# A change to a kernel

A Trainium2 kernel in raw Bass. Each change is traced through the code before it is run; then its result is given, and at the end why.

## The inputs

From the reference program:

~~~python
kernel_name = 'mk_seq_preln_d1_jaxref_r4_23bb2a'
~~~

The reference program's inputs, by name, type and shape:

~~~text
L0_attn_x: float32 [8, 512, 256]
L0_attn_Wq: float32 [256, 256]
L0_attn_bq: float32 [256]
L0_attn_Wk: float32 [256, 256]
L0_attn_bk: float32 [256]
L0_attn_Wv: float32 [256, 256]
L0_attn_bv: float32 [256]
L0_attn_Wo: float32 [256, 256]
L0_attn_bo: float32 [256]
L0_ffn_router_w: float32 [256, 8]
L0_ffn_router_b: float32 [8]
L0_ffn_w_c_fc: float32 [8, 256, 1024]
L0_ffn_b_c_fc: float32 [8, 1, 1024]
L0_ffn_w_gate: float32 [8, 256, 1024]
L0_ffn_b_gate: float32 [8, 1, 1024]
L0_ffn_w_c_proj: float32 [8, 1024, 256]
L0_ffn_b_c_proj: float32 [8, 1, 256]
~~~

## The kernel

This version passes the check below. Parts that the changes do not touch are left out, as marked.

~~~python
import concourse.bass as bass
from concourse import mybir
from contextlib import ExitStack
import numpy as np
F32 = mybir.dt.float32
F32R = mybir.dt.float32r
BF16 = mybir.dt.bfloat16
I32 = mybir.dt.int32
ALU = mybir.AluOpType
ACT = mybir.ActivationFunctionType
AXX = mybir.AxisListType.X
P = 128
BATCH, T, C = 8, 512, 256
TT = T // P
CK = C // P
HEADS, DH = 16, 16
GH = 4
# ... lines 18 to 20 left out
MROW = ZROW + 1
ROWS = MROW + 1
SLOTS = 8
FILLS = 12
E, K, HID = 8, 2, 1024
CAP = int(1.2 * K * T // E)
EROWS = BATCH * CAP
NSLOT = E * EROWS
HK = HID // P
EPS = 1e-5
MASKED = -1e30
RSQRT_MAGIC = float(0x5F3759DF)
# ... lines 33 to 35 left out
FIRST_LO_AT = {"dve": ((8, 0, 3), 0), "pool": ((8, 0, 3), 1)}
SECOND_BANK = ((8, 2, 6), (8, 3, 2), (9, 0, 2))
LATE_FROM = (2, 2)
COS, SIN = 0, T
IDENT = 2 * T
CAUSAL = IDENT + P
# ... lines 42 to 48 stand in the diff
    eng.wait_ge(sem, n)
def wait_apart(eng, sem, n, passed):
    wait(eng, sem, n)
    if not isinstance(n, int):
        eng.sem_inc(passed, 1)
def there(b, first, last):
    return not isinstance(b, int) or first <= b <= last
def product3(nc, out, pairs):
    terms = [(w[0], x[0]) for w, x in pairs] + [(w[1], x[0]) for w, x in pairs] + [(w[0], x[1]) for w, x in pairs]
    for i, (w, x) in enumerate(terms):
        last = nc.tensor.matmul(out, w, x, start=(i == 0), stop=(i == len(terms) - 1))
    return last
class Region:
    def __init__(self, nc, place):
        self.nc, (self.at, self.end) = nc, place
    def skip(self, size):
        self.at += size
    def take(self, name, shape, dt=F32):
        offset = self.at
        self.at += int(np.prod(shape[1:])) * (2 if dt == BF16 else 4)
        assert self.at <= self.end
        return self.nc.alloc_sbuf_tensor_at(name, shape, dt, offset=offset, align_bytes=4)[:]
def set_apart(nc, ctx, name, size):
    place = nc.sbuf_base, nc.sbuf_base + size
    ctx.enter_context(nc.sbuf_tensor(name, [P, size // 4], F32))
    assert nc.sbuf_base == place[1]
    return place
def attention_phase(nc, d, rt, block, outer):
    ctx = ExitStack()
    with ctx:
        def sb(name, shape, dt=F32):
            return ctx.enter_context(nc.sbuf_tensor(name, shape, dt))
        def sem(name):
            rt[name] = outer.enter_context(nc.semaphore(name))
            return rt[name]
        early, late, kept = (Region(nc, rt[name]) for name in ("early", "late", "kept"))
        rope_table = early.take("rope_table", [P, 2 * T])
        cos, sin = rope_table[:, COS:COS + T], rope_table[:, SIN:SIN + T]
        consts = kept.take("consts_sb", [P, NCONST - 2 * T])
# ... lines 88 to 93 stand in the diff
        tri_bf = kept.take("tri_bf", [P, P], BF16)
        ones_bf = kept.take("ones_bf", [P, P], BF16)
        zeros = early.take("zeros", [P, NSLOT * C // P // FILLS])
        wq = [early.take(f"wq_{part}", [P, CK, C], F32R) for part in ("hi", "lo")]
        wk = [early.take(f"wk_{part}", [P, CK, C], F32R) for part in ("hi", "lo")]
        wv = [early.take(f"wv_{part}", [P, CK, C], F32R) for part in ("hi", "lo")]
        wr = kept.take("wr", [P, CK, 32])
        bqk = sb("bqk", [P, 4])
        bv_all = sb("bv_all", [P, C])
        bo_all = kept.take("bo_all", [P, C])
        rb_all = kept.take("rb_all", [P, E])
        attn = late.take("attn", [P, TT, C])
        attnT = late.take("attnT", [P, CK, T])
        xr = late.take("xr", [P, TT, C])
        pv_sb = late.take("pv_sb", [P, T])
        wo = late.take("wo", [P, CK, C])
        hT = late.take("hT", [P, CK, T])
        x1 = late.take("x1", [P, TT, C])
        raw_q, raw_k = (late.take(f"raw_{side}", [P, CK, C]) for side in "qk")
        raw_v = Region(nc, (late.at, late.end)).take("raw_v", [P, CK, C])
        hn = Region(nc, (late.at - 4 * CK * C * 2, late.end)).take("hn", [P, 2, TT, C])
        x_in = early.take("x_in", [P, TT, C])
        stats1 = sb("stats1", [P, TT, 6])
        mv1 = sb("mv1", [P, TT, 2])
        rs1 = sb("rs1", [P, 3, TT])
        xn = early.take("xn", [P, TT, C])
        xnT = [early.take(f"xnT_{part}", [P, CK, T], F32R) for part in ("hi", "lo")]
        qk_b = early.take("qk_b", [P, 2, T])
# ... lines 122 to 149 left out
        ps = rt["ps"]
# ... lines 151 to 183 left out
        PIECES = {
# ... lines 185 to 224 left out
        def last_piece(b, g, u):
# ... lines 226 to 228 left out
            at = keys.index((g, u))
            for back in range(1, 2 * len(keys)):
# ... lines 231 to 233 left out
                kind, n = PIECES[gg, uu]
# ... lines 235 to 260 left out
        def _(sp):
            def load_x(b):
                wait(sp, xn_done, b)
                sp.dma_start(x_in[:], d["x"][bass.ts(b, T), :].rearrange("(t p) c -> p t c", p=P)).then_inc(ld_x, 16)
# ... lines 265 to 273 left out
            def load_first_stack(n):
                sp.wait_ge(st_first[n], 16)
                for i in range(2):
# ... lines 277 to 279 left out
                    rows = (qst, kst)[n][2 * DH * i:2 * DH * (i + 1), 0].rearrange("r h t -> r (h t)").bitcast(F32)
                    sp.dma_start(rows, (q, k)[n]).then_inc(ld_stack[0], 16)
            def load_stack(b, g):
# ... lines 283 to 285 left out
                for i in range(2):
# ... lines 287 to 289 left out
                    for stack, src in ((qst, q), (kst, k)):
                        rows = stack[2 * DH * i:2 * DH * (i + 1), g].rearrange("r h t -> r (h t)").bitcast(F32)
                        sp.dma_start(rows, src).then_inc(ld_stack[g], 16)
# ... lines 293 to 324 left out
            sp.dma_start(consts[:], d["consts"][:, 2 * T:]).then_inc(ld_const, 16)
            for i, (w_sb, name) in enumerate(((raw_q, "wqT"), (raw_k, "wkT"), (raw_v, "wvT"))):
                if i == 2:
                    sp.dma_start(rope_table, d["consts"][:, 0:2 * T]).then_inc(ld_w, 16)
# ... lines 329 to 349 left out
        def _(pe):
            mm = nc.tensor.matmul
# ... lines 352 to 364 left out
            def mask2(u):
                j = u // 2
                at = P * j - min(P * j, T - 2 * P)
# ... lines 368 to 373 left out
            def pass1(b, g, u):
# ... lines 375 to 378 left out
                for hh, bank in enumerate(scores1(u, width)):
                    h = 2 * pr + hh
                    last = mm(bank, qst[0:MROW, g, h, bass.ts(i, P)], kst[0:MROW, g, h, 0:width],
                              start=False, stop=True, skip_group_check=True)
                last.then_inc(p1_done, 1)
            def pass2(t, g, u):
# ... lines 385 to 388 left out
                if u >= PAIRED:
                    for hh in range(2):
                        last = mm(in_pairs(banks2(u)[0])[:, hh, :], kst[0:ROWS, g, 2 * pr + hh, bass.ts(j, P)], qst[0:ROWS, g, 2 * pr + hh, q0:T],
                                  start=False, stop=True, skip_group_check=True)
                    last.then_inc(p2_done, 1)
# ... lines 394 to 398 left out
            def pv(t, bt, g, j):
# ... lines 400 to 404 left out
                for h in range(GH):
                    last = mm(pvb[32 * h:32 * h + DH + 1, P * j:T], v_sb[:, bt % 2, j, GH * g + h, :], probs[:, j % 2, h, P * j:T],
                              start=(j == 0), stop=(j == TT - 1))
                last.then_inc(pv_done, 1)
            def turn(dst, src_of, n):
                for k in range(n):
                    last = nc.tensor.transpose(dst[:, bass.ts(k, P)], src_of(k), ident)
                return last
            def piece(b, g, u):
                kind, n = PIECES[g, u]
# ... lines 415 to 424 left out
                elif kind == "A":
                    wait(pe, pv_out, s - 2)
                    turn(misc, lambda k: pv_sb[:, bass.ts(k, P)], TT).then_inc(atT_done, 1)
                elif kind == "X":
                    wait(pe, xn_done, b + 2)
                    turn(misc, lambda k: xn[:, k, bass.ts(n, P)], TT).then_inc(xT_done, 1)
# ... lines 431 to 434 left out
                elif kind == "V":
                    for k in range(2):
                        last = product3(nc, misc[:, bass.ts(k, C)],
                                       [([x[:, c, bass.ts(2 * n + k, P)] for x in xnT], [w[:, c, :] for w in wv])
                                        for c in range(CK)])
                    last.then_inc(v_done, 1)
                elif kind == "T":
                    wait(pe, at_out, 4 * b)
                    turn(misc, lambda k: attn[:, k, bass.ts(n, P)], TT).then_inc(oT_done, 1)
                elif kind == "O":
                    wait(pe, oT_out, 2 * b)
                    for k in range(2):
                        for c in range(CK):
                            last = mm(misc[:, bass.ts(k, C)], attnT[:, c, bass.ts(2 * n + k, P)], wo[:, c, :],
                                      start=(c == 0), stop=(c == CK - 1))
                    last.then_inc(o_done, 1)
                elif kind == "H":
                    wait(pe, h_done, b - 1)
                    turn(misc, lambda k: hn[:, b % 2, k, bass.ts(n, P)], TT).then_inc(hT_done, 1)
                elif kind == "L":
                    wait(pe, hT_out, 2 * (b - 1))
                    for c in range(CK):
                        for k in range(TT):
                            last = mm(misc[32 * k:32 * k + 32, 0:P], wr[:, c, :], hT[:, c, bass.ts(k, P)],
                                      start=(c == 0), stop=(c == CK - 1))
                    last.then_inc(lt_done, 1)
# ... lines 461 to 463 left out
                elif kind == "F":
# ... lines 465 to 473 left out
                    for j in range(TT):
                        last = mm(out[:, :, 1, :], ones_bf[:],
                                  onehot_bf[:, j, 0:1, :].to_broadcast([P, TT, E]), start=False, stop=(j == TT - 1))
                    last.then_inc(pf_done, 1)
            def body(b):
                for g in range(4):
                    s = 4 * b + g
                    for u in range(SLOTS):
                        if (g, u) not in before_late(b):
                            continue
                        first, second = there(b, 0, 7), not isinstance(b, int) or 0 <= s - 2 <= 31
# ... lines 485 to 518 left out
        def _(act):
            A = nc.scalar.activation
            def exps(t, u):
                j, pr = u // 2, u % 2
                q0 = min(P * j, T - 2 * P)
                if u >= PAIRED:
# ... lines 525 to 527 left out
                    A(probs[:, j % 2, 2 * pr:2 * pr + 2, P * j:T],
                      in_pairs(banks2(u)[0])[:, :, P * j - q0:T - q0], ACT.Exp,
                      scale=float(DH) ** -0.5).then_inc(exp_done, 1)
                    return
                for hh in range(2):
# ... lines 533 to 535 left out
                    A(probs[:, j % 2, 2 * pr + hh, P * j:T], ps[:, banks2(u)[hh], P * j - q0:T - q0], ACT.Exp,
                      scale=float(DH) ** -0.5).then_inc(exp_done, 1)
# ... lines 538 to 583 left out
            for n in range(CK):
                act.dma_start(bqk[:, n:n + 1], d["bq"][bass.ts(n, P)].rearrange("(p a) -> p a", a=1)).then_inc(ld_w, 16)
# ... lines 586 to 591 left out
            act.dma_start(wr[:, :, 0:E], d["wr"].rearrange("(k p) n -> p k n", p=P)).then_inc(ld_w, 16)
# ... lines 593 to 615 left out
        def _(dve):
            V = nc.vector
            count = [0]
            def settle(steps_per_body, b, k, ins):
                ins.then_inc(dve_step, 1)
# ... lines 621 to 627 left out
            def layer_stats(chain, src, stats, mv, done):
                for k in range(TT):
                    ins = V.bn_stats(stats[:, k, :], src[:, k, :])
# ... lines 631 to 633 left out
                for k in range(TT):
                    ins = V.bn_aggr(mv[:, k, :], stats[:, k, :])
                ins.then_inc(done, 1)
            def normalise(dst, src, mv, rs, done):
                for k in range(TT):
                    ins = V.tensor_scalar(dst[:, k, :], src[:, k, :], mv[:, k, 0:1], rs[:, 1, k:k + 1],
                                          ALU.subtract, ALU.mult)
                ins.then_inc(done, 1)
            def root(chain, mv, rs, done):
# ... lines 643 to 645 left out
                for it in range(3):
                    chain(V.tensor_tensor(a, y, y, ALU.mult))
                    chain(V.scalar_tensor_tensor(a, a, -0.5, v, ALU.mult, ALU.mult))
                    ins = V.scalar_tensor_tensor(y, a, 1.5, y, ALU.add, ALU.mult)
                    if it < 2:
                        chain(ins)
                ins.then_inc(done, 1)
# ... lines 653 to 659 left out
            def route(chain, b, part):
                if part == 0:
                    wait(dve, lg_done, b - 1)
                    V.tensor_tensor(logits[:], misc[:, 0:P].rearrange("p (t r) -> p t r", t=TT)[:, :, 0:E],
                                    rb_all[:].unsqueeze(1).to_broadcast([P, TT, E]), ALU.add).then_inc(lg_out, 1)
# ... lines 665 to 672 left out
                V.tensor_tensor(dlt[:], top[:, 1, :], top[:, 0, :], ALU.subtract).then_inc(dlt_done, 1)
# ... lines 674 to 680 left out
            def slots(chain, b, part):
                if part == 0:
                    wait(dve, pf_done, b - 1)
                    V.tensor_tensor(posm[:], misc[:, 0:TT * K * E].rearrange("p (t k e) -> p t k e", t=TT, k=K),
                                    onehot[:], ALU.mult).then_inc(pf_out, 1)
# ... lines 686 to 697 left out
            def body_slot(chain, b, g, u):
                s = 4 * b + g
                if u == 4 and piece_there(b, g, "A"):
                    at = misc.rearrange("p (t h r) -> p t h r", t=TT, h=GH)
# ... lines 702 to 706 left out
                    V.tensor_tensor(attn[:, :, g3 * GH * DH:(g3 + 1) * GH * DH].rearrange("p t (h r) -> p t h r", h=GH),
                                    at[:, :, :, 0:DH], rden[:].unsqueeze(3).to_broadcast([P, TT, GH, DH]),
                                    ALU.mult).then_inc(at_out, 1)
# ... lines 710 to 715 left out
                if (g, u - 1) in V_AT and there(b, -1, 6):
# ... lines 717 to 719 left out
                    V.tensor_tensor(v_sb[:, (b + 1) % 2, 2 * n:2 * n + 2, :, 0:DH],
                                    bank_of(b, g, u - 1).rearrange("p (k h r) -> p k h r", k=2, h=HEADS),
                                    bv_all[:].rearrange("p (a h r) -> p a h r", a=1, h=HEADS).to_broadcast([P, 2, HEADS, DH]),
                                    ALU.add).then_inc(v_out, 1)
                if (g, u) in ((3, 2), (3, 3)) and piece_there(b, g, "O"):
# ... lines 725 to 728 left out
                    V.tensor_tensor(x1[:, 2 * n:2 * n + 2, :], bank_of(b, g, 1 + n).rearrange("p (k c) -> p k c", k=2),
                                    xr[:, 2 * n:2 * n + 2, :], ALU.add).then_inc(o_out, 1)
# ... lines 731 to 753 left out
                if (g, u) in ((1, 3), (1, 6), (2, 0), (2, 5)) and there(b, -1, 6):
# ... lines 755 to 758 left out
                    V.tensor_tensor(rope_s[:, n % 2, :], rope_s[:, n % 2, :], sin, ALU.mult).then_inc(sin_done, 1)
# ... lines 760 to 795 left out
            def split_lo(i):
                raw_w, w = ((raw_q, wq), (raw_k, wk), (raw_v, wv))[i]
                dve.wait_ge(w_high, i + 1)
                V.tensor_tensor(w[1], raw_w, w[0].bitcast(F32), ALU.subtract).then_inc(w_split, 1)
# ... lines 800 to 806 left out
            V.tensor_copy(causal_bf[:], consts[:, CAUSAL - 2 * T:CAUSAL - 2 * T + P]).then_inc(made, 1)
            V.tensor_copy(later_bf[:], consts[:, LATER - 2 * T:LATER - 2 * T + P]).then_inc(made, 1)
            V.tensor_copy(tri_bf[:], consts[:, TRI - 2 * T:TRI - 2 * T + P]).then_inc(made, 1)
# ... lines 810 to 834 left out
        def _(pool):
            G = nc.gpsimd
            def rsqrt(before, mv, rs, done, newton_step):
                k = [0]
                def step(ins):
                    k[0] += 1
                    ins.then_inc(newton_step, 1)
# ... lines 842 to 851 left out
                G.tensor_tensor(y, y, a, ALU.mult).then_inc(done, 1)
            NEWTON = 13
            def body_slot(b, g, u):
# ... lines 855 to 863 left out
                if (g, u - 1) in Q_AT and there(b, -1, 6):
# ... lines 865 to 867 left out
                    G.tensor_tensor(rope_c[:, n % 2, :], qk_b[:, n % 2, :], cos, ALU.mult).then_inc(cos_done, 1)
                first = isinstance(b, int) and b == -1
                if (g, u) in ((1, 5), (2, 2)) and first:
# ... lines 871 to 873 left out
                    G.tensor_tensor(hilo[:, n, 1, :], rope_s[:, n % 2, :], hilo[:, n, 0, :].bitcast(F32),
                                    ALU.subtract).then_inc(hilo_done, 1)
                if (g, u) in ((1, 5), (2, 0), (2, 2), (2, 7)) and not first and there(b, 0, 6):
# ... lines 877 to 882 left out
                    G.tensor_tensor(hilo[:, n, 1, :], rope_s[:, n % 2, :], hilo[:, n, 0, :].bitcast(F32),
                                    ALU.subtract).then_inc(hilo_done, 1)
# ... lines 885 to 900 left out
            def fill(n):
                flat = rt["tok"].rearrange("n c -> (n c)").rearrange("(p x) -> p x", p=P)
                pool.wait_ge(z_ready, 1)
                pool.dma_start(flat[:, bass.ts(n, zeros.shape[1])], zeros[:]).then_inc(st_zero, 16)
# ... lines 905 to 911 left out
            pool.dma_start(kst[ZROW:ROWS].rearrange("r g h t -> r (g h t)"),
                          d["rows"][1:2].bitcast(F32R).to_broadcast([2, NG * GH * T])).then_inc(ld_ones, 16)
            pool.dma_start(qst[ZROW:MROW].rearrange("r g h t -> r (g h t)"), d["rows"][0:1].bitcast(F32R))\
                .then_inc(ld_ones, 16)
            G.memset(zeros[:], 0.0).then_inc(z_ready, 1)
# ... lines 917 to 928 left out
def constants():
# ... lines 930 to 934 left out
    table = np.zeros((P, NCONST), np.float32)
    table[:, COS:COS + T] = np.cos(ang)
    table[:, SIN:SIN + T] = np.sin(ang) * np.where(dim % 2 == 0, -1.0, 1.0)[:, None]
    table[:, IDENT:IDENT + P] = np.eye(P)
    table[:, CAUSAL:CAUSAL + P] = np.where(r[None, :] > r[:, None], MASKED, 0.0)
# ... lines 940 to 945 stand in the diff
        rt[name] = outer.enter_context(nc.semaphore(name))
        return rt[name]
    region = Region(nc, rt["early"])
    raw = rt["raw"] = region.take("raw", [P, 2, 2 * HID])
    w0 = rt["w0"] = [[region.take(f"w{kind}0_{part}", [P, 2 * HID], F32R) for kind in "fgp"] for part in ("hi", "lo")]
# ... lines 951 to 953 left out
    def load_weights(sp, e, j, epar):
        src = d[("wf", "wg", "wp")[j]][e].rearrange("(k p) n -> p k n", p=P)
        dst = raw[:, (3 * epar + j) % 2, :].rearrange("p (k n) -> p k n", k=src.shape[1])
        sp.dma_start(dst, src).then_inc(ld_raw[(3 * epar + j) % 2], 16)
# ... lines 958 to 973 left out
    def split_first_lo(eng, ops, j):
        eng.wait_ge(w_half, j + 1)
        ops.tensor_tensor(w0[1][j], raw[:, j % 2, :], w0[0][j].bitcast(F32), ALU.subtract).then_inc(w_lo_done[j], 1)
# ... lines 977 to 979 left out
    rt.update(load_weights=load_weights, load_first_weights=load_first_weights,
              split_first_hi=split_first_hi, split_first_lo=split_first_lo)
# ... lines 982 to 992 left out
def expert_phase(nc, d, rt, block):
    FULL = 3 * P
    BLK = ((0, FULL), (FULL, FULL), (2 * FULL, EROWS - 2 * FULL))
    WMAX = BLK[2][1]
    RING = 12
    NT = tuple(-(-w // P) for _, w in BLK)
    TB = (0, NT[0], NT[0] + NT[1])
    NTE = sum(NT)
    OB = 5
    WP = 2 * HID // 8
    ctx = ExitStack()
    with ctx:
        def sb(name, shape, dt=F32):
            return ctx.enter_context(nc.sbuf_tensor(name, shape, dt))
        def sem(name):
            return ctx.enter_context(nc.semaphore(name))
# ... lines 1009 to 1012 left out
        b_fc, b_gate, rows = rt["b_fc"], rt["b_gate"], rt["rows"]
        b_proj = sb("b_proj", [P, 2, C])
        xh = sb("xh", [P, 2, CK, WMAX], F32R)
        xl = sb("xl", [P, 2, CK, WMAX], F32R)
        ah = sb("ah", [P, RING, WMAX], F32R)
        al = sb("al", [P, RING, WMAX], F32R)
        fc = sb("fc", [P, 2, WMAX])
        gated = sb("gated", [P, 2, WMAX])
        hid = sb("hid", [P, 2, WMAX])
        o_sb = sb("o_sb", [P, OB, C])
        ps = rt["ps"]
        FC, GATE, TURN, PROJ = 0, 2, 4, 6
# ... lines 1025 to 1028 left out
        st_o = [sem(f"st_o{i}") for i in range(OB)]
        w_split, w_ready = sem("w_slice"), rt["w_ready"]
        turned, xh_done, xl_done = sem("turned"), sem("xh_done"), sem("xl_done")
        fc_done, gate_done, fc_out, gated_done = sem("fc_done"), sem("gate_done"), sem("fc_out"), sem("gated_done")
        hid_done, ah_done, al_done = sem("hid_done"), sem("ah_done"), sem("al_done")
        LAST = E - 1
        NB = TT * K
        def in_batches(tile):
            return [tile.rearrange("p (i t c) -> p i t c", i=2, t=TT)[:, i] for i in range(2)]
        got = [half for kind in range(2) for w_ in (w_hi, w_lo) for half in in_batches(w_[0][kind][:].bitcast(F32))]
        got_late = [half for w_ in (w_hi, w_lo) for half in in_batches(w_[0][2][:].bitcast(F32))]
        spent = Region(nc, rt["early"])
        spent.skip(4 * 2 * 2 * HID)
        y_rows = [raw[:, 0, :], raw[:, 1, :], spent.take("y_spent0", [P, 2 * HID])]
# ... lines 1043 to 1049 stand in the diff
        part = sb("part", [P, BATCH * TT])
        slot_w = sb("slot_w", [P, 2, BATCH * TT])
        sorted_rows, sort_step = sem("sorted_rows"), sem("sort_step")
# ... lines 1053 to 1072 stand in the diff
            return 3 * half + (3 * par + j) // 2
        def nth_rows(half, par, n):
            return 3 * half + (3 * par + n) // 2
        def real(e):
            return not isinstance(e, int) or 0 <= e < E
        def experts(eng, body):
            body(0, 0)
            with eng.Fori(0, E // 2 - 1) as i:
                body(i, 1)
                body(i + 1, 0)
            body(E // 2 - 1, 1)
        def tiles(n):
            return [(k, min(P, BLK[n][1] - P * k)) for k in range(NT[n])]
        def side(par, n):
            return (3 * par + n) % 2
        def slots_at(name, e, off, size):
            return rt[name][bass.ds(e * EROWS + off, size), :]
        def turns(e, n, hc, at, late_at):
            if isinstance(e, int) and (e, n) == (0, 1):
                return (0, 1) if hc == late_at else ()
            return ((hc - at) // 2,) if hc in (at, at + 2) and real(step_of(e, n + 1)[0]) else ()
        def late_slots(engine, e, c):
            if isinstance(e, int) and e == 0:
                for at in LATE_SLOTS[engine].get(c, ()):
                    rt["late_slot"][engine](*at)
        @block.sync
        def _(sp):
# ... lines 1100 to 1107 left out
            def load_bias(e, epar):
                sp.dma_start(b_proj[:, epar, :], d["bp"][e].to_broadcast([P, C])).then_inc(ld_bp[epar], 16)
            def store(e, n):
                for k, size in tiles(n):
                    q = TB[n] + k
                    wait(sp, tile_out, NTE * e + q + 1)
                    sp.dma_start(slots_at("o", e, BLK[n][0] + P * k, size), o_sb[0:size, q % OB, :]).then_inc(st_o[q % OB], 16)
            def body(half, par):
                e = 2 * half + par
                for n in range(3):
                    e2, n2 = step_of(e, n + 1)
                    last_rows = isinstance(e, int) and (e, n) == (0, 1)
                    if real(e2) and not last_rows:
                        if not (isinstance(e, int) and 3 * e + n < 1):
                            sp.wait_ge(turned, 2 * (3 * e + n))
# ... lines 1123 to 1128 left out
                        store(e0, n0)
                    late_slots("sp", e, 8 * n + HK - 1)
                    if last_rows:
                        sp.wait_ge(turned, 2)
                        for landed in rt["st_tok"]:
                            sp.wait_ge(landed, 16 * NB * BATCH // 2)
# ... lines 1135 to 1140 stand in the diff
                sp.wait_ge(landed, 16 * NB * (2 - i))
            load_rows(0, 0, 0)
            sp.wait_ge(rt["pv_done"], 4 * NG * BATCH)
            for landed in rt["st_tok"]:
                sp.wait_ge(landed, 16 * NB * (BATCH // 2 - 1))
            load_bias(0, 0)
            experts(sp, body)
            store(LAST, 2)
            for stored in st_o:
                sp.wait_ge(stored, 16 * NTE // OB * E)
            sp.wait_ge(st_y, 16 * (BATCH + BATCH - FINE))
            sp.wait_ge(rt["st_x1"], 16 * BATCH)
        @block.tensor
        def _(pe):
            mm = nc.tensor.matmul
            def turn(e, half, epar, n, c):
# ... lines 1157 to 1163 left out
                for k, size in tiles(n):
                    last = nc.tensor.transpose(ps[:, TURN + c, P * k:P * k + size], rows[0:size, par, k, bass.ts(c, P)],
                                               ident[0:size, 0:size])
                last.then_inc(turned, 1)
# ... lines 1168 to 1181 left out
            def project(e, n, par):
# ... lines 1183 to 1187 left out
                for k, size in tiles(n):
                    q = TB[n] + k
                    if not (isinstance(e, int) and NTE * e + q < 2):
                        pe.wait_ge(tile_out, NTE * e + q - 1)
# ... lines 1192 to 1196 left out
                    if at_end and k == 0:
                        for hc in range(HK):
                            pe.wait_ge(al_done, 8 * (3 * e + n) + hc + 1)
                            for i, (a_, w_) in enumerate(((0, wh), (0, wl), (1, wh))):
                                last = mm(ps[0:size, PROJ + q % 2, 0:C], a[hc][a_], w_[:, hc, :],
                                          start=(hc == 0 and i == 0), stop=(hc == HK - 1 and i == 2))
                        last.then_inc(proj_done, 1)
                        continue
                    product3(nc, ps[0:size, PROJ + q % 2, 0:C],
# ... lines 1206 to 1217 left out
                            turn(e2, half2, par2, n2, c)
                        late_slots("pe", e, 8 * n + hc)
            pe.wait_ge(ld_once, 16 * 2)
            turn(0, 0, 0, 0, 0)
            late_slots("pe", 0, -2)
            turn(0, 0, 0, 0, 1)
# ... lines 1224 to 1229 stand in the diff
            src = ps[:, TURN + c, 0:width]
            if high:
                eng.wait_ge(turned, k + 1)
                nc.scalar.activation(xh[:, par, c, 0:width], src, ACT.Copy).then_inc(xh_done, 1)
            else:
                eng.wait_ge(xh_done, k + 1)
                nc.vector.tensor_tensor(xl[:, par, c, 0:width], src, xh[:, par, c, 0:width].bitcast(F32), ALU.subtract)\
                    .then_inc(xl_done, 1)
        @block.scalar
        def _(act):
            A = nc.scalar.activation
            def silu(e, n, hc):
# ... lines 1242 to 1245 left out
                width = BLK[n][1]
                act.wait_ge(gated_done, u + 1)
# ... lines 1248 to 1250 left out
            def batch_rows(name, b):
                return name[bass.ts(b, T), :].rearrange("(t p) c -> p t c", p=P)
            def load_y(b):
                if b == 0:
                    act.wait_ge(w_ready, 3 * E)
                    act.wait_ge(rt["st_x1"], 16 * BATCH)
                if b >= BATCH // 2:
# ... lines 1258 to 1270 stand in the diff
                    width = BLK[n][1]
                    for hc in range(HK):
                        u = 8 * (3 * e + n) + hc
                        if isinstance(e, int) and e == LAST and (n, hc) in LOAD_Y_AT:
                            load_y(LOAD_Y_AT.index((n, hc)))
                        if isinstance(e, int) and e == LAST and (n, hc) in STORE_Y_AT:
                            store_y(STORE_Y_AT.index((n, hc)))
                        wait_apart(act, fc_done, u + 1, act_passed)
                        if not (isinstance(e, int) and u < 2):
                            wait_apart(act, gated_done, u - 1, act_passed)
                        A(fc[:, hc % 2, 0:width], ps[:, FC + hc % 2, 0:width], ACT.Identity,
                          bias=b_fc[:, e, hc:hc + 1]).then_inc(fc_out, 1)
# ... lines 1283 to 1286 left out
                        late_slots("act", e, 8 * n + hc)
            late_slots("act", 0, -2)
            act.wait_ge(ld_once, 16 * 2)
            for c in range(CK):
                split_in(act, 0, 0, 0, c, True)
# ... lines 1292 to 1299 stand in the diff
            def hid_hi(e, n, hc):
                u = 8 * (3 * e + n) + hc
                if isinstance(e, int) and u < 0:
                    return
                e, n, hc = (e, n, hc) if hc >= 0 else (*step_of(e, n - 1), HK - 1)
                gone = NTE * e + (TB[n] if hc >= RING - HK else (-NT[2], 0, TB[1])[n])
                if not (isinstance(gone, int) and gone <= 0):
                    dve.wait_ge(proj_done, gone)
                width = BLK[n][1]
                dve.wait_ge(hid_done, u + 1)
                V.tensor_copy(ah[:, (8 * n + hc) % RING, 0:width], hid[:, hc % 2, 0:width]).then_inc(ah_done, 1)
            def hid_lo(n, hc):
                u = 8 * (3 * LAST + n) + hc
                n, hc = (n, hc) if hc >= 0 else (n - 1, HK - 1)
                width, at = BLK[n][1], (8 * n + hc) % RING
                dve.wait_ge(ah_done, u + 1)
                dve.wait_ge(al_done, u)
                V.tensor_tensor(al[:, at, 0:width], hid[:, hc % 2, 0:width], ah[:, at, 0:width].bitcast(F32),
                                ALU.subtract).then_inc(al_done, 1)
            def sort_entries(step):
                slot, prob = (rt[name][:].rearrange("p (n k) -> p k n", k=K) for name in ("slot", "prob"))
                if step > 0:
                    dve.wait_ge(sort_step, step)
                if step == 0:
# ... lines 1324 to 1329 stand in the diff
                    V.tensor_scalar(in_turn[:, 0], in_turn[:, 1], -1.0, 1.0, ALU.mult, ALU.add).then_inc(sort_step, 1)
                elif step in (3, 5):
                    k = (step - 3) // 2
                    V.tensor_tensor(share[:, k], prob[:, 0], in_turn[:, k], ALU.mult)
                    V.tensor_tensor(part[:], prob[:, 1], in_turn[:, 1 - k], ALU.mult).then_inc(sort_step, 1)
                elif step in (4, 6):
# ... lines 1336 to 1360 stand in the diff
                for k, size in tiles(n):
                    for b, kind in COMBINE_AT.get((e, n, k), ()) if isinstance(e, int) else ():
                        combine(b, kind)
                    q = TB[n] + k
                    dve.wait_ge(proj_done, NTE * e + q + 1)
                    if not (isinstance(e, int) and NTE * e + q < OB):
                        dve.wait_ge(st_o[q % OB], 16 * (NTE // OB * e + q // OB))
                    V.tensor_tensor(o_sb[0:size, q % OB, :], ps[0:size, PROJ + q % 2, 0:C], b_proj[0:size, par, :],
                                    ALU.add).then_inc(tile_out, 1)
            def body(half, par):
                e = 2 * half + par
                for n in range(3):
                    width = BLK[n][1]
                    for hc in range(HK):
                        u = 8 * (3 * e + n) + hc
                        dve.wait_ge(gate_done, u + 1)
                        dve.wait_ge(fc_out, u + 1)
                        if not (isinstance(e, int) and u < 2):
                            dve.wait_ge(hid_done, u - 1)
                        V.scalar_tensor_tensor(gated[:, hc % 2, 0:width], ps[:, GATE + hc % 2, 0:width],
                                               b_gate[:, e, hc:hc + 1], fc[:, hc % 2, 0:width],
                                               ALU.add, ALU.mult).then_inc(gated_done, 1)
                        hid_hi(e, n, hc - 1)
                        if isinstance(e, int) and e == LAST and 8 * n + hc > 0:
                            hid_lo(n, hc - 1)
                        if isinstance(e, int) and (e, n) == (0, 2):
                            sort_entries(hc)
                        e0, n0 = step_of(e, n - 1)
                        if hc == 2 and real(e0):
# ... lines 1390 to 1395 stand in the diff
                        late_slots("dve", e, 8 * n + hc)
            late_slots("dve", 0, -2)
            for c in range(CK):
                split_in(dve, 0, 0, 0, c, False)
            rt["split_first_lo"](dve, V, 2)
            late_slots("dve", 0, -1)
            experts(dve, body)
# ... lines 1403 to 1410 stand in the diff
            def hid_lo(e, n, hc):
                u = 8 * (3 * e + n) + hc
                if isinstance(e, int) and u < 0:
                    return
                n, hc = (n, hc) if hc >= 0 else ((n - 1) % 3, HK - 1)
                width, at = BLK[n][1], (8 * n + hc) % RING
                pool.wait_ge(ah_done, u + 1)
                G.tensor_tensor(al[:, at, 0:width], hid[:, hc % 2, 0:width], ah[:, at, 0:width].bitcast(F32),
                                ALU.subtract).then_inc(al_done, 1)
            def body(half, par):
# ... lines 1421 to 1424 left out
                for n in range(3):
                    for hc in range(HK):
                        ahead = real(e + 1)
                        cols = slice(WP * hc, WP * (hc + 1))
                        src = raw[:, (3 * (1 - par) + n) % 2, cols]
                        if ahead:
# ... lines 1431 to 1440 left out
                            if hc == 0:
# ... lines 1442 to 1444 left out
                                if n == 2 and not (isinstance(e, int) and e < 1):
                                    pool.wait_ge(proj_done, NTE * e)
# ... lines 1447 to 1451 left out
                        if ahead:
                            pool.wait_ge(w_split, 8 * (3 * e + n) + hc + 1)
                            ins = G.tensor_tensor(w_lo[1 - par][n][:, cols], src,
                                                  w_hi[1 - par][n][:, cols].bitcast(F32), ALU.subtract)
                            if hc == HK - 1:
                                ins.then_inc(w_ready, 1)
                        late_slots("pool", e, 8 * n + hc)
            def stored(e, b):
                for q in range(NTE):
                    n = max(n for n in range(3) if TB[n] <= q)
                    first_row = BLK[n][0] + P * (q - TB[n])
                    if b * CAP <= first_row < (b + 1) * CAP:
                        pool.wait_ge(st_o[q % OB], 16 * (NTE // OB * e + q // OB + 1))
            def gather(b, k):
                e = LAST - 1 + k
                stored(e, b)
                buf = got_late[b % len(got_late)] if k else got[b]
                if k == 1 and b == 0:
                    pool.wait_ge(proj_done, NTE * LAST)
                if k == 1 and b >= len(got_late):
                    pool.wait_ge(summed, b - len(got_late) + 1)
                there_now = e * EROWS + (b + 1) * CAP
                for t in range(TT):
                    col = b * TT + t
                    G.indirect_dma_start(
                        out=buf[:, t, :], out_offset=None, in_=rt["o"][0:there_now],
# ... lines 1478 to 1492 stand in the diff
        def dram(name, shape):
            return nc.dram_tensor(name, shape, F32, kind="Internal").ap()
        rt = {
            "qk": dram("qk_parts", [BATCH, 2, 2, C, T]),
# ... lines 1497 to 1502 stand in the diff
            "late": set_apart(nc, ctx, "late", 4 * 4 * 2 * HID),
            "kept": set_apart(nc, ctx, "kept", 4 * 1536),
            "ps": ctx.enter_context(nc.psum_tensor("ps", [P, 8, T], F32)),
            "rows": ctx.enter_context(nc.sbuf_tensor("rows", [P, 2, 4, C], F32)),
            "b_fc": ctx.enter_context(nc.sbuf_tensor("b_fc", [P, E, HK], F32)),
            "b_gate": ctx.enter_context(nc.sbuf_tensor("b_gate", [P, E, HK], F32)),
# ... lines 1509 to 1514 left out
def kernel(**inputs):
# ... lines 1516 to 1523 left out
    arrays = {
        "x": attn("x").reshape(BATCH * T, C),
# ... lines 1526 to 1544 left out
~~~

## The check

Each version is built for the chip and then run in the instruction-level simulator with its race detector on. The run must end, and the outputs must be finite and agree with the reference within bounds. A version can fail by a data race, a semaphore race, a deadlock, NaN or inf, wrong values, a read of memory that it has not written, or a refusal by the build. The simulator fills memory that was never written with NaN and refuses most reads of bytes that still belong to an earlier tile. The race detector takes semaphore waits and drains, with what follows from them, as order. Queue order serves between TensorE's matmuls and transposes, except in the row-tile case below; on another engine it does not order a compute instruction's write after an earlier compute instruction's read, whatever the distance. It also counts as data races, when nothing orders them, two engines on one PSUM bank and 32-partition quadrant, reads included; two matmuls from different row tiles of one tiling mode into one bank and quadrant; and two Pool instructions in which different Q7 cores both read or both write the same 16 partitions, the cores being counted from each operand's start partition. A wait on an engine's compute instruction covers its earlier compute instructions. Most reads of SBUF or PSUM bytes last written under another tensor's name are refused, padding included.

## Change 1, to the kernel above

~~~diff
--- before.py
+++ after.py
@@ -42,7 +42,8 @@
 LATER = CAUSAL + P
 TRI = LATER + P
 RANK = TRI + P
-NCONST = RANK + E
+INDEX = RANK + E
+NCONST = INDEX + 1
 def wait(eng, sem, n):
     if isinstance(n, int) and n <= 0:
         return
@@ -88,6 +89,7 @@
         ident = consts[:, IDENT - 2 * T:IDENT - 2 * T + P]
         rank = consts[:, RANK - 2 * T:RANK - 2 * T + E]
         rt["ident"] = ident
+        rt["index"] = consts[:, INDEX - 2 * T:INDEX - 2 * T + 1]
         ident_bf = sb("ident_bf", [P, P], BF16)
         causal_bf = sb("causal_bf", [P, P], BF16)
         later_bf = sb("later_bf", [P, P], BF16)
@@ -940,6 +942,7 @@
     table[:, LATER:LATER + P] = np.where(r[:, None] > r[None, :], MASKED, 0.0)
     table[:, TRI:TRI + P] = r[:, None] < r[None, :]
     table[:, RANK:RANK + E] = E - np.arange(E)
+    table[:, INDEX] = r
     return table
 def first_weights(nc, d, rt, outer):
     def sem(name):
@@ -1043,7 +1046,19 @@
         spent.skip(2 * 4 * 2 * HID)
         y_rows.append(spent.take("y_spent1", [P, 2 * HID]))
         y = [half for tile in y_rows for half in in_batches(tile)]
-        FINE = 5
+        FINE, PICKED = 5, 6
+        spent = Region(nc, rt["early"])
+        spent.skip(4 * 2 * 2 * HID + 4 * 2 * HID)
+        select = spent.take("select", [P, 4, T])
+        spent.skip(2 * 4 * 2 * HID)
+        ahead_rows = spent.take("ahead_rows", [P, 2, TT, C])
+        wanted = rows[:, 0].rearrange("p k c -> p (k c)")
+        high_f = sb("high_f", [P, 2 * TT])
+        def tiles_of(b):
+            return range((b * CAP - BLK[2][0]) // P, ((b + 1) * CAP - 1 - BLK[2][0]) // P + 1)
+        PICKS = [(b, k) for b in range(PICKED, BATCH) for k in tiles_of(b)]
+        def picked_out(b, t):
+            return ps[:, t // 2, bass.ts(t % 2, C)] if b == PICKED else ps[:, 2 + t, 0:C]
         row_of = sb("row_of", [P, 2, BATCH * TT], I32)
         share = sb("share", [P, 2, BATCH * TT])
         in_turn = sb("in_turn", [P, 2, BATCH * TT])
@@ -1053,20 +1068,27 @@
         got_low, got_high = ([sem(f"got_{kind}{b}") for b in range(n)] for kind, n in (("low", BATCH), ("high", FINE)))
         ld_y = [sem(f"ld_y{i}") for i in range(BATCH // 2)]
         st_y = sem("st_y")
-        summed, low_sum, half_sum = sem("summed"), sem("low_sum"), sem("half_sum")
-        got_row = [[sem(f"got_row{b}_{i}") for i in range(TT)] for b in range(FINE, BATCH)]
+        summed, low_sum = sem("summed"), sem("low_sum")
+        half_sum = [sem(f"half_sum{b}") for b in range(FINE, BATCH)]
+        got_row = [[sem(f"got_row{b}_{i}") for i in range(TT)] for b in range(FINE, PICKED)]
+        got_ahead = [sem(f"got_ahead{i}") for i in range(2)]
+        st_wanted, ld_wanted, select_done, cleared = sem("st_wanted"), sem("ld_wanted"), sem("select_done"), sem("cleared")
+        pick_done, ahead_sum = sem("pick_done"), sem("ahead_sum")
         proj_done, tile_out = sem("proj_done"), sem("tile_out")
         act_passed, pool_passed = sem("act_passed"), sem("pool_passed_e")
         LOAD_Y_AT = ((0, 0), (0, 1), (0, 2), (0, 3), (0, 4), (0, 5), (0, 7), (1, 1))
         STORE_Y_AT = ((2, 4), (2, 5))
         COMBINE_IN = {(0, 5): (2, 0), (0, 7): (3, 0), (1, 5): (7, 0), (2, 5): (2, 1)}
+        SELECT_IN = {(1, 3): (0, 1), (1, 4): (2, 3)}
+        AHEAD_IN = {(2, 3): 6, (2, 4): 7}
         COMBINE_AT = {
             (LAST - 1, 2, 2): ((0, 0),), (LAST - 1, 2, 3): ((1, 0),),
             (LAST, 0, 0): ((4, 0),), (LAST, 0, 1): ((5, 0),), (LAST, 0, 2): ((6, 0),),
             (LAST, 1, 1): ((0, 1),), (LAST, 1, 2): ((1, 1),),
             (LAST, 2, 0): ((3, 1),), (LAST, 2, 1): ((4, 1),),
         }
-        COMBINE_LAST = ((5, 1), (6, 1), (7, 1))
+        COMBINE_LAST = ((6, 0), (5, 0), (6, 1), (5, 1), (6, 2), (6, 3), (5, 2), (5, 3), (7, 0), (7, 1), (7, 2), (7, 3))
+        STORE_LAST = ((6, 0), (5, 0), (6, 1), (5, 1), (7, 0), (7, 1))
         def step_of(e, n):
             return (e - 1, 2) if n < 0 else (e + 1, 0) if n > 2 else (e, n)
         def nth_weights(half, par, j):
@@ -1135,6 +1157,12 @@
                         load_rows(e2, n2, side(par, n + 1))
                     if n == 0 and real(e + 1):
                         load_bias(e + 1, 1 - par)
+                    if isinstance(e, int) and (e, n) == (LAST, 0):
+                        sp.wait_ge(sorted_rows, 1)
+                        sp.dma_start(rt["high"], high_f[:]).then_inc(st_wanted, 16)
+                        sp.wait_ge(st_wanted, 16)
+                        sp.wait_ge(turned, 2 * (3 * LAST + 2))
+                        sp.dma_start(wanted, rt["high"].rearrange("q n -> (q n)").rearrange("(a n) -> a n", a=1).to_broadcast([P, 2 * T]))                            .then_inc(ld_wanted, 16)
             sp.dma_start(b_fc[:], d["bf"]).then_inc(ld_once, 16)
             sp.dma_start(b_gate[:], d["bg"]).then_inc(ld_once, 16)
             for i, landed in enumerate(rt["st_tok"]):
@@ -1224,6 +1252,27 @@
             late_slots("pe", 0, -1)
             experts(pe, body)
             project(E - 1, 2, 1)
+            pe.wait_ge(select_done, len(PICKS))
+            pe.wait_ge(fc_out, 24 * E)
+            pe.wait_ge(gated_done, 24 * E)
+            out_of = {k: NTE * LAST + TB[2] + k + 1 for k in range(NT[2])}
+            pe.wait_ge(tile_out, out_of[2])
+            for at in range(TT):
+                for i, (b, k) in enumerate(PICKS):
+                    if b == PICKED:
+                        last = mm(picked_out(b, at), select[:, i, bass.ts(at, P)], o_sb[:, (TB[2] + k) % OB, :],
+                                  start=(k == tiles_of(b)[0]), stop=(k == tiles_of(b)[-1]))
+                last.then_inc(pick_done, 1)
+            for i, (b, k) in enumerate(PICKS):
+                if b == PICKED:
+                    continue
+                size = tiles(2)[k][1]
+                pe.wait_ge(tile_out, out_of[k])
+                for at in range(TT):
+                    last = mm(picked_out(b, at), select[0:size, i, bass.ts(at, P)], o_sb[0:size, (TB[2] + k) % OB, :],
+                              start=(k == tiles_of(b)[0]), stop=(k == tiles_of(b)[-1]))
+                    if k == tiles_of(b)[-1]:
+                        last.then_inc(pick_done, 1)
         def split_in(eng, e, n, par, c, high):
             k = 2 * (3 * e + n) + c
             width = BLK[n][1]
@@ -1258,13 +1307,11 @@
                     act.wait_ge(low_sum, b - BATCH // 2 + 1)
                 act.dma_start(y[b], batch_rows(rt["x1"], b)).then_inc(ld_y[b % (BATCH // 2)], 16)
             def store_y(b):
-                if b < FINE:
-                    act.wait_ge(summed, b + 1)
-                    act.dma_start(batch_rows(d["out"], b), y[b]).then_inc(st_y, 16)
-                    return
-                for i in range(2):
-                    act.wait_ge(half_sum, 2 * (b - FINE) + i + 1)
-                    act.dma_start(batch_rows(d["out"], b)[:, 2 * i:2 * i + 2], y[b][:, 2 * i:2 * i + 2]).then_inc(st_y, 16)
+                act.wait_ge(summed, b + 1)
+                act.dma_start(batch_rows(d["out"], b), y[b]).then_inc(st_y, 16)
+            def store_half(b, i):
+                act.wait_ge(half_sum[b - FINE], i + 1)
+                act.dma_start(batch_rows(d["out"], b)[:, 2 * i:2 * i + 2], y[b][:, 2 * i:2 * i + 2]).then_inc(st_y, 16)
             def body(half, par):
                 e = 2 * half + par
                 for n in range(3):
@@ -1292,8 +1339,10 @@
             late_slots("act", 0, -1)
             experts(act, body)
             silu(E, 0, -1)
-            for b in range(2, BATCH):
+            for b in range(2, FINE):
                 store_y(b)
+            for b, i in STORE_LAST:
+                store_half(b, i)
         @block.vector
         def _(dve):
             V = nc.vector
@@ -1324,6 +1373,7 @@
                     V.tensor_copy(slot_w[:], slot).then_inc(sort_step, 1)
                 elif step == 1:
                     V.tensor_tensor(row_of[:, 0], slot_w[:, 0], slot_w[:, 1], ALU.min)
+                    V.tensor_tensor(high_f[:], slot_w[:, 0, PICKED * TT:], slot_w[:, 1, PICKED * TT:], ALU.max)
                     V.tensor_tensor(row_of[:, 1], slot_w[:, 0], slot_w[:, 1], ALU.max).then_inc(sorted_rows, 1)
                     V.tensor_tensor(in_turn[:, 1], slot_w[:, 0], slot_w[:, 1], ALU.is_gt).then_inc(sort_step, 1)
                 elif step == 2:
@@ -1336,25 +1386,46 @@
                     k = (step - 3) // 2
                     V.tensor_tensor(share[:, k], share[:, k], part[:], ALU.add).then_inc(sort_step, 1)
             def combine(b, k):
-                fine = k == 1 and b >= FINE
                 if k == 0:
                     dve.wait_ge(ld_y[b % (BATCH // 2)], 16 * (b // (BATCH // 2) + 1))
                     dve.wait_ge(got_low[b], 16 * TT)
                 else:
                     dve.wait_ge(low_sum, b + 1)
-                    if not fine:
-                        dve.wait_ge(got_high[b], 16 * TT)
+                    dve.wait_ge(got_high[b], 16 * TT)
                 src = got_late[b % len(got_late)] if k else got[b]
                 for t in range(TT):
                     col = b * TT + t
-                    if fine:
-                        dve.wait_ge(got_row[b - FINE][t], 16)
                     ins = V.scalar_tensor_tensor(y[b][:, t, :], src[:, t, :], share[:, k, col:col + 1],
                                                  y[b][:, t, :], ALU.mult, ALU.add)
-                    if fine and t % 2 == 1:
-                        ins.then_inc(half_sum, 1)
-                if not fine:
-                    ins.then_inc((low_sum, summed)[k], 1)
+                ins.then_inc((low_sum, summed)[k], 1)
+            def combine_ahead(b):
+                dve.wait_ge(low_sum, b + 1)
+                dve.wait_ge(got_ahead[b - PICKED], 16 * TT)
+                for t in range(TT):
+                    col = b * TT + t
+                    ins = V.scalar_tensor_tensor(y[b][:, t, :], ahead_rows[:, b - PICKED, t, :], share[:, 1, col:col + 1],
+                                                 y[b][:, t, :], ALU.mult, ALU.add)
+                ins.then_inc(ahead_sum, 1)
+            def combine_last(b, t):
+                col = b * TT + t
+                if b < PICKED:
+                    dve.wait_ge(low_sum, b + 1)
+                    dve.wait_ge(got_row[b - FINE][t], 16)
+                    src = got_late[b % len(got_late)][:, t, :]
+                else:
+                    dve.wait_ge(ahead_sum, b - PICKED + 1)
+                    dve.wait_ge(pick_done, TT * (b - PICKED) + t + 1)
+                    src = picked_out(b, t)
+                ins = V.scalar_tensor_tensor(y[b][:, t, :], src, share[:, 1, col:col + 1], y[b][:, t, :], ALU.mult, ALU.add)
+                if t % 2 == 1:
+                    ins.then_inc(half_sum[b - FINE], 1)
+            def make_select(i):
+                b, k = PICKS[i]
+                dve.wait_ge(ld_wanted, 16)
+                first = float(LAST * EROWS + BLK[2][0] + P * k)
+                of_batch = wanted.rearrange("p (q b t) -> p b t q", b=2, t=TT)[:, b - PICKED]
+                V.tensor_scalar(select[:, i, :].rearrange("p (t q) -> p t q", t=TT), of_batch, first, rt["index"], ALU.subtract, ALU.is_equal)\
+                    .then_inc(select_done, 1)
             def tiles_out(e, half, n, par):
                 if n == 0:
                     dve.wait_ge(ld_bp[par], 16 * half + 16)
@@ -1390,6 +1461,11 @@
                             tiles_out(e0, half if n else half - (1 - par), n0, par if n else 1 - par)
                         if isinstance(e, int) and e == LAST and (n, hc) in COMBINE_IN:
                             combine(*COMBINE_IN[n, hc])
+                        if isinstance(e, int) and e == LAST and (n, hc) in SELECT_IN:
+                            for i in SELECT_IN[n, hc]:
+                                make_select(i)
+                        if isinstance(e, int) and e == LAST and (n, hc) in AHEAD_IN:
+                            combine_ahead(AHEAD_IN[n, hc])
                         e2, n2 = step_of(e, n + 1)
                         for c in turns(e, n, hc, 4, LAST_TURN["dve"]):
                             split_in(dve, e2, n2, side(par, n + 1), c, False)
@@ -1403,8 +1479,8 @@
             hid_hi(E, 0, -1)
             hid_lo(3, -1)
             tiles_out(LAST, LAST // 2, 2, 1)
-            for b, kind in COMBINE_LAST:
-                combine(b, kind)
+            for b, at in COMBINE_LAST:
+                combine_last(b, at)
         @block.gpsimd
         def _(pool):
             G = nc.gpsimd
@@ -1478,15 +1554,31 @@
                         in_offset=bass.IndirectOffsetOnAxis(ap=row_of[:, k, col:col + 1], axis=0),
                         bounds_check=there_now - 1, oob_is_err=False)\
                         .then_inc(got_row[b - FINE][t] if k == 1 and b >= FINE else (got_low, got_high)[k][b], 16)
+            def gather_ahead(b):
+                i, there_now = b - PICKED, LAST * EROWS
+                pool.wait_ge(low_sum, b + 1)
+                G.memset(ahead_rows[:, i], 0.0).then_inc(cleared, 1)
+                pool.wait_ge(cleared, i + 1)
+                for t in range(TT):
+                    col = b * TT + t
+                    G.indirect_dma_start(
+                        out=ahead_rows[:, i, t, :], out_offset=None, in_=rt["o"][0:there_now],
+                        in_offset=bass.IndirectOffsetOnAxis(ap=row_of[:, 1, col:col + 1], axis=0),
+                        bounds_check=there_now - 1, oob_is_err=False).then_inc(got_ahead[i], 16)
             late_slots("pool", 0, -1)
             experts(pool, body)
             pool.wait_ge(gate_done, 24 * LAST)
             pool.wait_ge(sorted_rows, 1)
             for i in range(OB):
                 pool.wait_ge(st_o[i], 16 * NTE // OB * (LAST - 1))
-            for k in range(2):
-                for b in range(BATCH):
-                    gather(b, k)
+            for b in range(BATCH):
+                gather(b, 0)
+            for b in range(2):
+                gather(b, 1)
+            for b in range(PICKED, BATCH):
+                gather_ahead(b)
+            for b in range(2, PICKED):
+                gather(b, 1)
 def build(nc, d):
     ctx = ExitStack()
     with ctx:
@@ -1497,6 +1589,7 @@
             "x1": dram("x1_rows", [BATCH * T, C]),
             "tok": dram("slot_tokens", [NSLOT, C]),
             "o": dram("slot_outputs", [NSLOT, C]),
+            "high": dram("high_rows", [P, 2 * TT]),
             "slot": ctx.enter_context(nc.sbuf_tensor("slot_all", [P, BATCH * TT * K], I32)),
             "prob": ctx.enter_context(nc.sbuf_tensor("prob_all", [P, BATCH * TT * K], F32)),
             "early": set_apart(nc, ctx, "early", 17 * 4 * HID),
~~~

### Trace

1. The diff, hunk by hunk.
 - Constants: one column `INDEX` added; `consts` in `kept` grows by 4 bytes; `rt["index"]` added.
 - Expert buffers: `select` and `ahead_rows` in `early`, `wanted` over `rows[:, 0]`, `high_f`, `PICKS`, `picked_out` (PSUM banks 0 to 5).
 - Semaphores: `half_sum` per batch, `got_row` for batch 5 only, and `got_ahead`, `st_wanted`, `ld_wanted`, `select_done`, `cleared`, `pick_done`, `ahead_sum`.
 - SP: `high_f` to DRAM and back as a broadcast at (LAST, 0).
 - PE: pick matmuls after the last `project`.
 - ACT: stores of halves in `STORE_LAST` order.
 - DVE: `high_f`, `make_select`, `combine_ahead`, `combine_last`.
 - Pool: `gather_ahead` and a new gather order.
 - Build: DRAM tensor `high`.

2. Numbers. CAP = 153, EROWS = 1224, BLK[2] = (768, 456), NT = (3, 3, 4), TB = (0, 3, 6), NTE = 10. `tiles_of(6)`: 150 // 128 = 1 to 302 // 128 = 2. `tiles_of(7)`: 303 // 128 = 2 to 455 // 128 = 3. PICKS = (6,1), (6,2), (7,2), (7,3), four entries, which fits `select` [P, 4, T].

3. Does the one-hot select the right rows? `high_f` holds [q, (b t)]. The DRAM row is (q b t), and `make_select` views it as "p b t q" with 128 q. The first base is 7*1224 + 768 + 128k, and `(wanted - first) == index` marks partition p for row first + p. Both scalars are fp32 and the values are far below 2^24. The matmul `select.T @ o_sb` then gives one row per token. Tile 3 uses `0:size` = 72 partitions on both operands. The arithmetic holds.

4. Places in `early`. `raw` takes 0 to 16384, then hi f, g, p and lo f, g, p take 8192 each. `select` starts at 24576 (hi g), the place the `got` list gives to got[4] and got[5] if parity 0 is `w0`; that assignment is in left-out lines, but the `load_y` waits on `low_sum` agree with it. `ahead_rows` starts at 24576 + 8192 + 16384 = 49152 (lo g, got[6] and got[7]) and ends at 57344, below 69632.

5. Is `select` written while combine(4,0) or (5,0) may still be reading on DVE? Those run in `tiles_out(7, 0)` at (1,2). At (1,3) `hid_hi` issues a `tensor_copy` that increments `ah_done`, and `hid_lo` then has `dve.wait_ge(ah_done, u + 1)`. That wait covers the earlier DVE instructions, and it comes before `make_select(0)`. Ordered.

6. `ahead_rows`: `pool.wait_ge(low_sum, b + 1)` is 7 for b = 6 and 8 for b = 7, so got[6] and got[7] have been consumed. The memset is followed by `pool.wait_ge(cleared, i + 1)` and then the gathers, so rows skipped by the bounds check read as written zeros. The source is o[0:8568]. The eight calls of `gather(b, 0)` have waited for all ten tiles of expert 6, and the stores of expert 7 lie above that range.

7. `wanted` over rows[:, 0]: `side(1, n)` = (3 + n) % 2 gives side 0 for (7,1). Its two turns bring `turned` to 2*23 = 46, and SP waits for 2*(21+2) = 46. The later (7,2) load goes to side 1. `sp.wait_ge(st_wanted, 16)` orders the DRAM round trip, and `sorted_rows` sits on a DVE instruction after `high_f`. Closed.

8. Could the new waits lock up? SP at (7,0) needs `turned` 46, which PE reaches during n = 0 without rows (7,2). Pool's gather(0,1) and gather(1,1) need tiles 0 to 2 of expert 7, stored after DVE's (1,2). `gather_ahead(7)` needs low_sum 8, reached at (1,5). DVE's `combine_ahead(6)` at (2,3) comes later than all of these. gather(2,1) needs tile 3, put out at (2,2), and DVE waits for it at (2,5). gather(5,1) needs tiles 6 and 7, and is used only in `combine_last`. No cycle appears.

9. Store counts: five whole stores and six halves make 11, and SP waits 16*(8 + 3) = 16*11. `half_sum[1]` reaches 1 after (6,1) and 2 after (6,3); the stores follow that order. Equal.

10. PE picks: may banks 0 to 5 be written? `fc_out` and `gated_done` at 192 clear the ACT reads of banks 0, 1 and the DVE reads of banks 2, 3. The DVE reads of banks 4, 5 precede `tile_out` 79. `o_sb` slots: q = 7, 8, 9 are slots 2, 3, 4. Tile_out 79 covers q = 8, and batch 7 waits 80 for q = 9. Inputs are ready.

11. Grouping within a bank: `picked_out(6, t)` = `ps[:, t // 2, bass.ts(t % 2, C)]`, so t = 0 and t = 1 are both in bank 0, and t = 2 and t = 3 both in bank 1. The groups run one after another. The Trainium skill's PSUM page says a start clears only the bits, not data, so the finished half keeps its sums. The values are right.

12. Does DVE read bank 0 while PE writes it? PE, trip at = 0: two matmuls into bank 0 columns 0 to 255, then `last.then_inc(pick_done, 1)` gives 1. PE, trip at = 1: two matmuls into bank 0 columns 256 to 511, with no wait between the trips. DVE: the first entry of `COMBINE_LAST` is (6, 0), which does `dve.wait_ge(pick_done, TT * (b - PICKED) + t + 1)` = 1, then reads `picked_out(6, 0)`, bank 0, all 128 partitions.

13. Is there another order? For the read to follow the at = 1 matmuls, DVE would need pick_done >= 2 beforehand; its other wait there is `ahead_sum` >= 1, its own semaphore. For the matmuls to follow the read, PE would need a DVE increment issued after combine_last(6,0). PE's waits before the batch 6 loop are `select_done` 4, `fc_out`, `gated_done` and `tile_out` 79, all from earlier work. Even its later wait, tile_out 80, precedes the read. So nothing orders them.

14. The same page says a TensorE write and a VectorE read on one bank and quadrant collide even at disjoint columns. The check counts this as a data race. Bank 1 repeats it: (6,2) waits for 3 while trip at = 3 writes bank 1. Batch 7 uses banks 2 to 5, one per t, so it has no such pair.

15. Weighing: layouts, space reuse, semaphore counts and waits up to the tail close. The unclosed pair is the read of `picked_out(6, 0)` after pick_done 1 against PE's at = 1 matmuls into the same bank. It stands on every schedule as an unordered pair. The forecast is a data race by PSUM bank conflict.

Verdict before the run: it fails with a data race (chance of passing: 6 in 100).

### Result

The version failed with a data race.

~~~text
PsumBankConflict: PSUM bank conflict (core 0): DVE READ(ps) and the earlier PE WRITE(ps) both use PSUM bank 0, partitions 0-31, and nothing orders them: the earlier instruction is PE instruction #7628 and engine DVE is only synchronized with PE instructions through #7626.
Prior Instruction I-12085 :  PE Matmult out=[dt.float32@ps_set+256:[[4096, 128], [1, 256]]] in=[dt.float32@o_sb_set+768:[[1280, 128], [1, 256]], dt.float32@select_8803_set+640:[[2048, 128], [1, 128]]] start_tensor_calc=False stop_tensor_calc=True tile_size=(128, 128) tile_position=(0, 0)  update:S[pick_done]++1
Current Instruction I-14689 : DVE TensorScalarPtr wait:S[pick_done]>=1 out=[dt.float32@y_spent1_8802_set:[[2048, 128], [1, 256]]] in=[dt.float32@ps_set:[[4096, 128], [1, 256]], dt.float32@share_set+56:[[64, 128], [1, 1]], dt.float32@y_spent1_8802_set:[[2048, 128], [1, 256]]] op0=AluOpType.mult reverse0=False op1=AluOpType.add reverse1=False apply_transpose=False is_tensor_scalar_addr=False is_scalar_tensor_tensor=True is_tensor_tensor_scan=False negate_second_output=False 
~~~

## Trying a fix

Steps 12 and 13 found this fault: matmul #7628, at `ps_set+256`, is the closing one of trip at = 1, while the DVE read of `ps_set` columns 0 to 255 waits only `S[pick_done]>=1`, reaching #7626. Step 14's bank 1 pair needs the same cure: count both halves.

~~~diff
--- before.py
+++ after.py
@@ -1415,5 +1415,6 @@
                 else:
                     dve.wait_ge(ahead_sum, b - PICKED + 1)
-                    dve.wait_ge(pick_done, TT * (b - PICKED) + t + 1)
+                    whole_bank = t + 2 - t % 2 if b == PICKED else t + 1
+                    dve.wait_ge(pick_done, TT * (b - PICKED) + whole_bank)
                     src = picked_out(b, t)
                 ins = V.scalar_tensor_tensor(y[b][:, t, :], src, share[:, 1, col:col + 1], y[b][:, t, :], ALU.mult, ALU.add)
~~~

Batch 6 now waits for 2, 2, 4 and 4, so no read of bank 0 or 1 begins before both of its groups end; batch 7 writes banks 2 to 5 and keeps 5 to 8. PE reaches every count from `tile_out` 79 and 80, both given before `COMBINE_LAST`, so no cycle arises. No space or semaphore is added. The remaining risk is a fault hidden in the unrun tail, such as batch 7's picks, the half stores or wrong values. Chance of passing: 88 in 100.

The patched version passed the check.

The run confirms that rounding the batch 6 waits up to 2 and 4 closes the pair in bank 0 and its like in bank 1, and the check found no further fault in the tail; the patched version was not run on a chip. The patch cures the fault. It gives up the overlap of reading token tile 0 or 2 while PE writes its neighbour. Batch 7 has one bank per result and needs nothing.

## Why change 1 failed

The rule comes from the check's text and the Trainium skill's PSUM page: a TensorE write and a VectorE read in one bank and quadrant collide even at disjoint columns, raising an error and mostly giving the reader wrong data. Before the change the tail combined rows that Pool had gathered into SBUF, so no late matmul shared a bank with these reads. A chip would be harmed when the two overlap in time; that is not run.

The trace in hindsight. Steps 12 to 14 decided it, and they hold. Recounted: `tiles_of(6)` is 1 and 2, `tiles_of(7)` is 2 and 3, `tile_out` targets are 79 and 80, `turned` is 46, and the store count is 11. The patched version passes, which settles for the simulator the questions of `select`, `ahead_rows`, `wanted` and the gather order. Step 4 rested on left-out lines for which expert weights hold `got`, and said so.

To carry over. When matmul results are handed to another engine one by one through a semaphore, check that the next result still being written lies in another PSUM bank or another 32-partition quadrant, not just other columns. If results share a bank and quadrant, let the reader's count cover every result there, or let the matmul engine wait for the reader before it writes the next one.
